# A change to a kernel

A Trainium2 kernel in raw Bass for eight cores. Each change is traced through the code before it is run; then its result is given, and at the end why.

## The inputs

The reference program's inputs, by name, type and shape, before any split over the cores:

~~~text
x: float32 [8, 224, 512]
ctx_1024: float32 [8, 750, 512]
L0_attn_Wq: float32 [512, 512]
L0_attn_Wkv_short: float32 [512, 1024]
L0_attn_Wkv_long: float32 [512, 1024]
L0_attn_Wo: float32 [512, 512]
L0_attn_mix_weight: float32 []
L0_attn_decay_factor: float32 []
L0_xattn_Wq: float32 [512, 512]
L0_xattn_Wkv: float32 [1024, 512]
L0_xattn_Wo: float32 [512, 512]
L0_ffn_router_w: float32 [512, 4]
L0_ffn_router_b: float32 [4]
L0_ffn_wq: float32 [4, 512, 512]
L0_ffn_bq: float32 [4, 512]
L0_ffn_wk: float32 [4, 512, 512]
L0_ffn_bk: float32 [4, 512]
L0_ffn_wv: float32 [4, 512, 512]
L0_ffn_bv: float32 [4, 512]
L0_ffn_wo: float32 [4, 512, 512]
L0_ffn_bo: float32 [4, 512]
~~~

## The kernel

This version passes the check below. Parts that the changes do not touch are left out, as marked.

~~~python
from contextlib import ExitStack
import concourse.bass as bass
from concourse import mybir
ALU = mybir.AluOpType
ACT = mybir.ActivationFunctionType
AX = mybir.AxisListType
F32 = mybir.dt.float32
F32R = mybir.dt.float32r
CORES, L, D, H, E, C = 8, 224, 512, 16, 4, 750
HD = D // H
T = L // 2
QT = L // T
KC = D // 128
M = KC
R = 128 // HD
# ... lines 16 to 22 left out
NST = 2
NPV = 2
SPLIT_ROWS = 3 * HD
DMA = 16
class BankRing:
    def __init__(self, tiles, order, new_sem, name):
        self.tiles, self.at = tiles, {job: i for i, job in enumerate(order)}
# ... lines 30 to 43 left out
class Chain:
    def __init__(self, eng, sem):
        self.eng, self.sem, self.k = eng, sem, 0
    def add(self, ins):
# ... lines 48 to 65 left out
class Stage:
    def __init__(self, name, new_sem, passes, key_tiles, key_size, scale, slots, score_jobs, max_row, rows):
        self.passes, self.kt, self.ks, self.scale, self.slots = passes, key_tiles, key_size, scale, slots
        self.score_jobs, self.max_row, self.rows = score_jobs, max_row, rows
        self.tiles = passes * R * key_tiles
        self.pv_uses = 1 + passes * R
        def s(what):
            return new_sem(f"{name}_{what}")
        self.loaded = s("loaded")
        self.normed = s("normed")
        self.high_ready = s("high_ready")
        self.stack_ready = [s(f"stack_ready{r}") for r in range(R)]
        self.score_ready = s("score_ready")
        self.score_read = s("score_read")
        self.max_turned = s("max_turned")
        self.max_in_stack = s("max_in_stack")
        self.st_ready = s("st_ready")
        self.exp_done = s("exp_done")
        self.p_used = s("p_used")
        self.pv_free = s("pv_free")
        self.dve_chain = s("dve_chain")
        self.o_ready = s("o_ready")
# ... lines 88 to 91 left out
    for job in jobs:
# ... lines 93 to 97 left out
        for j, job in enumerate(jobs):
# ... lines 99 to 111 left out
        mm = pe.matmul(o, a, b, start=(i == 0), stop=(i == len(products) - 1))
    return mm
def pe_channels(pe, ring, job, j, w, xnt, tiles=range(2), half_way=None):
    for c in tiles:
# ... lines 116 to 118 left out
        mm = pe_products(pe, ring.bank(job)[:, c * L:(c + 1) * L],
                         [([part[:, k, m * 128:(m + 1) * 128] for part in w], [part[:, k, :] for part in xnt])
                          for k in range(KC)], half_way if c == 0 else None)
        if c == 1:
            mm.then_inc(ring.ready, 1)
def pe_values(pe, ring, job, t, w, src, size):
    take_bank(pe, ring, job)
    pe_products(pe, ring.bank(job)[0:size, :],
                [([part[:, k, t * size:(t + 1) * size] for part in src], [part[:, k, :] for part in w])
                 for k in range(KC)]).then_inc(ring.ready, 1)
# ... lines 129 to 131 left out
def pe_take_scores(pe, g, n, k):
    if k == 0:
        pe.wait_ge(g.exp_done, n * g.tiles + NST)
    elif k >= NST:
        pe.wait_ge(g.score_read, n * g.score_jobs + (k - NST + 1))
def pe_scores(pe, g, st, n, p, r, j, q_stack, k_stack, rows, decay):
    job = (p * R + r) * (M // 2) + j
    pe_take_scores(pe, g, n, job)
    for a in range(2):
        for q in range(QT):
            o = st[job % NST][0:T, a, q * L:(q + 1) * L]
            mm = pe.matmul(o, q_stack[0:rows, r, 2 * j + a, q * T:(q + 1) * T], k_stack[0:rows, r, 2 * j + a, :],
# ... lines 144 to 147 left out
def pe_turn_maxima(pe, g, n, pv, neg_max, ident):
    pe.wait_ge(g.score_read, (n + 1) * g.score_jobs)
    pe.wait_ge(g.pv_free, n * g.pv_uses + 1)
    for p in range(g.passes):
        for q in range(QT):
            mm = pe.transpose(pv[0][0:H, p * L + q * T:p * L + (q + 1) * T], neg_max[:, p, q, :], ident[0:T, 0:T])
    mm.then_inc(g.max_turned, 1)
def pe_value_products(pe, g, bank, r, t, ones, v, p, with_sums=True):
    for sums in range(1 + with_sums):
        for m in range(M):
            head = R * m + r
            left = ones[0:g.ks, :] if sums else v[0:g.ks, t, head * HD:(head + 1) * HD]
# ... lines 160 to 166 stand in the diff
        if i >= NST:
            fill(i - NST)
        pe.wait_ge(g.exp_done, n * g.tiles + (i + 1))
        if i < g.tiles:
            p, r, t = tiles[i]
            for m in range(M):
                o = st[i % NST][0:g.ks, m // 2, (m % 2) * L:(m % 2 + 1) * L]
                mm = pe.matmul(o, k_stacks[p][0:g.rows[p], r, m, t * g.ks:(t + 1) * g.ks],
                               q_stack[0:g.rows[p], r, m, :], start=True, stop=not decays[p])
# ... lines 176 to 187 stand in the diff
    for r in range(R):
        group_done(q, r)
        mm = pe.matmul(ring.bank(job)[0:T, 0:D // 2], o[:, r, q * T:(q + 1) * T], w[:, r, columns(h)],
                       start=(r == 0), stop=(r == R - 1))
# ... lines 192 to 204 left out
    return slice(h * (D // 2), (h + 1) * (D // 2))
def halves_of_rows():
    return [slice(q, q + 1) for q in range(QT)]
def act_transposed(act, ring, job, j, xnt):
# ... lines 209 to 220 stand in the diff
        c.normalised += 1
        dve.bn_aggr(c.mean_var[:, q, :], c.stats[:, q, 0:groups, :].rearrange("p g s -> p (g s)")
                    ).then_inc(c.root_in, 1)
    veps, root, inv, rstd, step = (t[:, rows] for t in (c.veps, c.root, c.inv, c.rstd, c.step))
    dve.wait_ge(c.root_in, c.normalised)
    chain.add(dve.tensor_scalar(veps, c.mean_var[:, rows, 1], EPS, None, ALU.add))
    dve.wait_ge(c.root_out, c.normalised)
    chain.link(dve.reciprocal(inv, root))
    for q in range(rows.start, rows.stop):
        chain.add(dve.scalar_tensor_tensor(out=c.step[:, q:q + 1], in0=c.inv[:, q:q + 1], scalar=c.veps[:, q:q + 1],
                                           in1=c.inv[:, q:q + 1], op0=ALU.mult, op1=ALU.mult))
    chain.wait()
    chain.link(dve.tensor_scalar(step, step, -0.5, 1.5, ALU.mult, ALU.add))
# ... lines 234 to 238 left out
def dve_maxima(dve, g, st, n, p, r, j, neg_max):
    job = (p * R + r) * (M // 2) + j
    dve.wait_ge(g.score_ready, n * g.score_jobs + (job + 1))
    dve.tensor_reduce(neg_max[:, p, :, M * r + 2 * j:M * r + 2 * j + 2], st[job % NST][0:T, :, 0:2 * L]
                      .rearrange("p a (q n) -> p q a n", q=QT), AX.X, ALU.max, negate=True
                      ).then_inc(g.score_read, 1)
def dve_max_rows(dve, g, n, pv, max_row):
    dve.wait_ge(g.max_turned, n + 1)
    dve.tensor_copy(max_row[:, 0:g.passes, :].rearrange("h p n -> h (p n)"), pv[0][0:H, 0:g.passes * L]
                    ).then_inc(g.pv_free, 1)
def dve_residual(dve, normed, chain, ring, stage, c):
    for q, rows in enumerate(halves_of_rows()):
        for h in range(2):
            job, part = f"{stage}.out{2 * q + h}", c.x_sb[:, q, columns(h)]
            wait_done(dve, ring, job)
            dve.tensor_tensor(part, part, ring.bank(job)[0:T, 0:D // 2], ALU.add).then_inc(ring.freed(job), 1)
            wait_read(dve, ring, job)
            chain.add(dve.bn_stats(c.stats[:, q, h, :], part))
# ... lines 257 to 263 stand in the diff
            group = p * R + r
# ... lines 265 to 270 stand in the diff
                                     in1=bank[:, 0:L], op0=ALU.mult, op1=ALU.mult).then_inc(g.pv_free, 1)
            dve.wait_ge(g.pv_free, 3 + group)
            if p:
                o_chain.link(dve.tensor_tensor(o, o, weighted[:], ALU.add))
def dve_norm_split(dve, g, n, chain, o_chain, pv, recip, weighted, o_split, ahead_of):
    for r in range(R):
        bank = pv[r % NPV]
        ahead_of(r)
        dve.wait_ge(g.p_used, n * g.tiles + ((r + 1) * g.kt + g.slots))
        spans = [slice(0, L)] if r < R - 1 else [slice(q * T, (q + 1) * T) for q in range(QT)]
        for span in spans:
            high, low = o_split[:, 0, r, span], o_split[:, 1, r, span]
            chain.link(dve.reciprocal(recip[:, span], bank[:, L:2 * L][:, span]))
            dve.tensor_tensor(high, recip[:, span], bank[:, span], ALU.mult)
            product = dve.tensor_tensor(weighted[:, span], recip[:, span], bank[:, span], ALU.mult)
# ... lines 286 to 290 left out
            o_chain.link(dve.tensor_tensor(low, weighted[:, span], high.bitcast(F32), ALU.subtract))
def load_max_rows(eng, g, n, q_stack, max_row):
    eng.wait_ge(g.pv_free, n * g.pv_uses + 2)
    for p in range(g.passes):
        row = g.max_row + p
        eng.dma_start(q_stack[row:row + 1, :, :, :].rearrange("o r m n -> o (r m) n").bitcast(F32),
                      max_row[:, p, :].bitcast(F32)).then_inc(g.max_in_stack, DMA)
def load_stack(eng, ready, r, stack, high, low, high_blocks, low_block):
    src = slice(HD * r, HD * (r + 1))
    for block in high_blocks:
        eng.dma_start(stack[HD * block:HD * (block + 1), r, :, :].bitcast(F32), high[src, :, :].bitcast(F32)
                      ).then_inc(ready, DMA)
    eng.dma_start(stack[HD * low_block:HD * (low_block + 1), r, :, :].bitcast(F32), low[src, :, :].bitcast(F32)
# ... lines 304 to 315 left out
class Common:
    def __init__(self, nc, ctx):
        def sb(name, shape, dt=F32):
            return ctx.enter_context(nc.sbuf_tensor(name, shape, dt))
        self.bank_pair = ctx.enter_context(nc.psum_tensor("bank", [128, NA, 512], F32))
        self.bank = [self.bank_pair[:, i, :] for i in range(NA)]
        self.st_all = ctx.enter_context(nc.psum_tensor("st", [128, 2 * NST, 512], F32))
        self.st = [self.st_all[:, 2 * i:2 * i + 2, :] for i in range(NST)]
        self.pv = [ctx.enter_context(nc.psum_tensor(f"pv{i}", [128, 512], F32)) for i in range(NPV)]
# ... lines 325 to 338 left out
        self.router_w, self.router_bias = sb("router_w", [128, KC, E]), sb("router_bias", [T, E])
# ... lines 340 to 342 left out
        self.new_sem = lambda name: ctx.enter_context(nc.semaphore(name))
# ... lines 344 to 346 left out
        self.ones = sb("ones", [128, HD])
# ... lines 348 to 350 left out
        with ExitStack() as raw_scope:
            self.w = raw_scope.enter_context(nc.sbuf_tensor("w", [128, 5, KC, D], F32))
        self.w_split = sb("w_split", [128, 5, KC, D], F32R)
        self.raw_loaded = [ctx.enter_context(nc.semaphore(f"raw_loaded{i}")) for i in range(RAWS)]
        with ExitStack() as first_scope:
            self.w_first = [first_scope.enter_context(nc.sbuf_tensor(f"w_first_{half}", [128, KC, D], F32R))
                            for half in ("high", "low")]
def attentions(nc, c, x_in, a_weights, mix, decay, dist_in, ident_in, ctx_in, x_weights, cos_in, sin_in, rot_in,
               e_weights, router_w, router_b, value_bias):
    with ExitStack() as ctx:
        def sb(name, shape, dt=F32, scope=ctx):
            return scope.enter_context(nc.sbuf_tensor(name, shape, dt))
        new_sem = c.new_sem
        def outs(stage):
            return [f"{stage}.out{i}" for i in range(2 * QT)]
        names_a = ("q", "ks", "kl")
        split_a = [f"a.{name}{j}" for name in names_a for j in range(2)]
        values_a = [f"a.{name}{q}" for name in ("vs", "vl") for q in range(QT)]
        along_scores = ["x.k0", "x.k1", "x.rk0", "x.k2", "x.rk1", "x.k3", "x.rk2", "x.k4"]
        at_turn = ["x.rk3", "x.k5"]
        along_tiles = {0: ["x.rk4", "x.k6"], 2: ["x.rk5", "x.k7"], 4: ["x.rk6"], 6: ["x.rk7"]}
# ... lines 372 to 374 left out
        order = (["a.xnt0", "a.xnt1"] + split_a + values_a + along_scores + at_turn
                 + [job for jobs in along_tiles.values() for job in jobs] + at_join + outs("a") + at_norm
                 + ["x.xnt0", "x.xnt1"] + queries_x + ["x.rq0", "x.rq1"] + at_stack
                 + along_x + ["x.max0"] + outs("x"))
        turned = [job for job in order if job[:3] in ("x.r",) or job[2] == "r"]
# ... lines 380 to 386 stand in the diff
        x_loaded = [new_sem(f"a_x_loaded{q}") for q in range(QT)]
        knobs_loaded, dist_loaded = new_sem("a_knobs_loaded"), new_sem("a_dist_loaded")
        a_w_loaded = {name: new_sem(f"a_w_loaded_{name}") for name in ("q", "ks", "vs", "kl", "vl", "out")}
        x_w_loaded = {name: new_sem(f"x_w_loaded_{name}") for name in ("q", "k", "v", "out")}
        ctx_loaded = new_sem("x_ctx_loaded")
# ... lines 392 to 403 left out
        summed = new_sem("x_summed")
# ... lines 405 to 410 left out
        with ExitStack() as raw_scope:
            ctx_raw = sb("x_ctx", [128, KC, C], F32, raw_scope)
        ctx_low = sb("x_ctx_low", [128, KC, C], F32R)
        with ExitStack() as bias_scope:
            dist, distances = sb("a_dist", [T, QT, L], F32, bias_scope), sb("a_distances", [T, QT, L], F32R, bias_scope)
        q_raw, diagonal, rot = sb("x_q_raw", [128, M, L]), sb("a_diagonal", [T, T], F32R), sb("x_rot", [128, 128])
        q_stack = sb("q_stack", [128, R, M, L], F32R)
        o_sb = sb("o", [128, R, L])
        xnt_rot = sb("xnt_rot", [128, KC * L])
        xnt = xnt_rot[:].rearrange("p (k n) -> p k n", k=KC)
        sin_part = xnt_rot[:].rearrange("p (s n) -> p s n", s=2)
        recip, weighted = sb("recip", [128, L]), sb("weighted", [128, L])
# ... lines 423 to 425 left out
        knobs, alpha = sb("a_knobs", [128, 2]), sb("a_alpha", [128, 2])
        slope, slope_high, is_flat = sb("a_slope", [128, 1]), sb("a_slope_high", [128, 1], F32R), sb("a_is_flat", [128, 1])
        key_scale, exp_scale = sb("a_key_scale", [128, 1]), sb("a_exp_scale", [128, 1])
        with ExitStack() as early_scope:
            w_halves = [[sb(f"a_w_{half}{i}", [128, KC, D], F32R, early_scope) for half in ("high", "low")]
# ... lines 431 to 437 stand in the diff
            high = {name: sb(f"a_{name}_high", [128, M, L], F32R, self_scope) for name in names_a}
            low = {name: sb(f"a_{name}_low", [128, M, L], F32R, self_scope) for name in names_a}
            k_stacks = [sb(f"a_k_stack{p}", [128, R, M, L], F32R, self_scope) for p in range(2)]
            vs = [sb(f"a_v{p}", [T, QT, D], F32, self_scope) for p in range(2)]
        ctx_high = sb("x_ctx_high", [128, KC, C], F32R)
        v = sb("x_v", [CK, CKT, D])
        q_high = sb("x_q_high", [128, M, L], F32R)
        k_stack = sb("x_k_stack", [128, R, M, C], F32R)
        a_w = {name: w[:, i, :, :] for i, name in enumerate(("q", "ks", "kl", "out"))} | {
            name: w_values[name][:] for name in w_values}
        x_w = {name: w[:, i, :, :] for name, i in (("k", 4), ("q", 0), ("v", 1), ("out", 2))}
        x_high, x_low = ({name: c.w_split[:, i, :, :] for name, i in places}
                         for places in ((("k", 2), ("v", 4)), (("k", 4), ("v", 1))))
        split_weights = ["ks", "kl", "vs", "vl"]
        a_w_parts = {name: w_halves[i % 2] for i, name in enumerate(split_weights)}
        split_behind = {None: "ks", "a.q1": "kl", "a.ks1": "vs", "a.kl1": "vl"}
        decays = [(diagonal, distances), None]
# ... lines 455 to 458 left out
        p_x, pair_space = spaces[:x.slots], spaces[x.slots:x.slots + 2]
        x_pairs = x.tiles // 2 - 1
        def x_adds(i):
            return (group_tiles - 1) * (i // group_tiles) + max(1, i % group_tiles)
        def rotated(job):
            j = int(job[-1])
            if job[3] == "q":
                part = slice(2 * j, 2 * j + 2)
                cos_j, sin_j = (t[:, 0:L].unsqueeze(1).broadcast_to([128, 2, L]) for t in (cos, sin))
                return q_raw[:, part, :], q_high[:, part, :], cos_j, sin_j, 2 * L
# ... lines 469 to 474 left out
        def steps_of(job):
            return [(job, k) for k in range(1 if job[2] == "r" else KC)]
        def spread(jobs, places):
            steps = [step for job in jobs for step in steps_of(job)]
            return [steps[i * len(steps) // places:(i + 1) * len(steps) // places] for i in range(places)]
        beside_a = spread(along_scores, jobs_a)
# ... lines 481 to 485 left out
        for i in range(R * group_tiles):
            x_order.append(("tile", i))
            left = jobs_x - first_mixed
            jobs = [("job", first_mixed + k) for k in range(i * left // mixed_tiles, (i + 1) * left // mixed_tiles)
# ... lines 490 to 492 left out
            issued = first_mixed + min(i + 1, mixed_tiles) * left // mixed_tiles
# ... lines 494 to 509 left out
        def _(sp):
# ... lines 511 to 533 left out
            for r in range(R):
                load_stack(sp, a.stack_ready[r], r, q_stack, high["q"], low["q"], *Q_BLOCKS)
                load_stack(sp, a.stack_ready[r], r, k_stacks[0], high["ks"], low["ks"], *K_BLOCKS)
            sp.wait_ge(long_ready[R - 1], DMA * long_loads)
            load(a_w["out"], a_weights["out"], a_w_loaded["out"])
            load_max_rows(sp, a, 0, q_stack, max_row)
# ... lines 540 to 545 left out
            sp.wait_ge(a.p_used, a.tiles + a.slots)
# ... lines 547 to 549 left out
            sp.wait_ge(low_ready, len(context_keys))
# ... lines 551 to 553 left out
            for r in range(R):
                load_stack(sp, x.stack_ready[r], r, q_stack, q_high, q_raw, *Q_BLOCKS)
            for r in range(R):
# ... lines 557 to 560 left out
                sp.dma_start(q_stack[x.max_row:x.max_row + 1, r, :, :].bitcast(F32),
# ... lines 562 to 566 left out
        def _(pool):
            pool.memset(c.eps[:], EPS).then_inc(c.eps_set, 1)
            pool.memset(c.nothing[:], 0.0).then_inc(c.nothing_set, 1)
            pool.memset(c.ones[:], 1.0).then_inc(constants_set, 1)
            pool.memset(one_row[:], 1.0).then_inc(constants_set, 1)
            pool.wait_ge(constants_set, 2)
            pool.memset(k_stacks[1][SPLIT_ROWS:SPLIT_ROWS + 1, :, :, :].bitcast(F32), 0.0
# ... lines 574 to 576 left out
            for r in range(R):
                load_stack(pool, long_ready[r], r, k_stacks[1], high["kl"], low["kl"], *K_BLOCKS)
# ... lines 579 to 582 left out
                pool.tensor_tensor(raw, raw, cos_j, ALU.mult).then_inc(cos_ready, 1)
            def split_sum(job):
                raw, high_part, _, _, _ = rotated(job)
                done = turned.index(job) + 1
                pool.wait_ge(summed, done)
# ... lines 588 to 599 stand in the diff
            for job in turned_queries:
                cosines(job)
            for i in range(2 * x_pairs):
                r, t = divmod(i, group_tiles)
                if t == 0:
                    continue
                total, p_i = pair_space[r % len(pair_space)][0:CK], p_x[i % x.slots][0:CK]
                pool.wait_ge(x.exp_done, 2 * (i + 1))
# ... lines 608 to 611 left out
                pool.tensor_tensor(total, p_x[(i - 1) % x.slots][0:CK] if t == 1 else total, p_i, ALU.add
                                   ).then_inc(pair_added, 1)
        @block.scalar
        def _(act):
            act.sem_inc(a.exp_done, NST)
            def evacuate(job):
# ... lines 618 to 623 left out
                if stage == "a" and what in names_a:
                    if what == "ks":
                        act.wait_ge(bias_ready, 1)
                    act.activation(high[what][:, 2 * j:2 * j + 2, :].rearrange("p c n -> p (c n)"),
                                   bank[:, 0:2 * L], ACT.Identity,
                                   scale=key_scale[:, 0:1] if what == "ks" else 1.0).then_inc(a.high_ready, 1)
                    return
                if stage == "a":
                    to, source = vs[what == "vl"][:, j, :], bank[0:T, :]
                elif what == "v":
                    to, source = v[:, j, :], bank[0:CK, :]
                elif what == "q":
                    to, source = q_raw[:, 2 * j:2 * j + 2, :].rearrange("p c n -> p (c n)"), bank[:, 0:2 * L]
# ... lines 637 to 654 left out
            def round_context(tiles):
                for k in tiles:
                    act.copy(ctx_high[:, k, :], ctx_raw[:, k, :]).then_inc(ctx_rounded, 1)
            for job in split_a:
                evacuate(job)
                round_behind(job)
                if job == "a.kl0":
                    act.wait_ge(x_w_loaded["k"], DMA)
                    act.wait_ge(a_w_split, split_weights.index("kl") + 1)
# ... lines 664 to 674 left out
            act.activation(alpha[:, 0:1], knobs[:, 0:1], ACT.Exp, scale=-1.0).then_inc(mix_in, 1)
            evacuate_all(along_scores + at_turn)
            def behind_exps(i):
                evacuate_all(along_tiles.get(i - NST, ()))
                k, rest = divmod(i - 7, 2)
# ... lines 680 to 687 stand in the diff
            evacuate_all(at_norm)
            act.wait_ge(summed, len(context_keys))
            evacuate_all(["x.xnt0", "x.xnt1"] + queries_x)
            for job in turned_queries:
                raw, high_part, _, _, _ = rotated(job)
                act.wait_ge(summed, turned.index(job) + 1)
# ... lines 694 to 697 left out
            for i in range(x.tiles):
                act.wait_ge(x.p_used, i + 1)
                if 0 <= i - x.slots < 2 * x_pairs:
                    act.wait_ge(pair_added, x_adds(i - x.slots))
                p_banks, st_banks = (p_x[i % x.slots][0:CK].rearrange("p (a b) n -> p a (b n)", a=2),
                                     c.st[tile_slot(i)][0:CK, :, 0:2 * L])
                if i < mixed_tiles:
                    for h in range(2):
                        act.wait_ge(x.st_ready, 2 * i + h + 1)
                        act.activation(p_banks[:, h, :], st_banks[:, h, :], ACT.Exp, scale=x.scale
                                       ).then_inc(x.exp_done, 1)
                else:
                    act.wait_ge(x.st_ready, 2 * (i + 1))
                    act.activation(p_banks, st_banks, ACT.Exp, scale=x.scale).then_inc(x.exp_done, 2)
                if i in first_weight_at:
                    k = first_weight_at.index(i)
# ... lines 714 to 717 left out
        def _(dve):
            chain = Chain(dve, a.dve_chain)
            dve.sem_inc(a.pv_free, 1)
            def sin_half(job):
                j = turned.index(job)
                _, _, _, sin_j, size = rotated(job)
                wait_done(dve, ring, job)
                if j >= 2:
                    dve.wait_ge(summed, j - 1)
                dve.tensor_tensor(blocks(sin_part[:, j % 2, 0:size], job), blocks(ring.bank(job)[:, 0:size], job),
                                  sin_j, ALU.mult).then_inc(ring.freed(job), 1)
            def rotate(job):
                j = turned.index(job)
# ... lines 731 to 733 left out
                dve.tensor_tensor(raw, raw, blocks(sin_part[:, j % 2, 0:size], job), ALU.add).then_inc(summed, 1)
# ... lines 735 to 745 left out
            def prepare_bias():
# ... lines 747 to 755 left out
                chain.link(dve.tensor_copy(key_scale[:], exp_scale[:]))
                chain.link(dve.reciprocal(exp_scale[:], key_scale[:]))
                dve.tensor_scalar(exp_scale[:], exp_scale[:], a.scale, None, ALU.mult).then_inc(bias_ready, 1)
# ... lines 759 to 763 left out
            def split_behind_job(job):
                if job in split_behind:
                    name = split_behind[job]
                    high_part, low_part = a_w_parts[name]
                    dve.wait_ge(a_w_rounded, split_weights.index(name) + 1)
# ... lines 769 to 774 left out
            for i, job in enumerate(split_a):
                name, part = job[2:-1], slice(2 * int(job[-1]), 2 * int(job[-1]) + 2)
                dve.wait_ge(a.high_ready, i + 1)
                dve.scalar_tensor_tensor(
                    out=low[name][:, part, :].rearrange("p c n -> p (c n)"), in0=ring.bank(job)[:, 0:2 * L],
                    scalar=key_scale[:, 0:1] if name == "ks" else 1.0,
# ... lines 781 to 789 left out
            for k in range(KC):
# ... lines 791 to 793 left out
            fed = [[job for job, _ in steps if job in turned] for steps in beside_a]
            for i in range(jobs_a):
                dve_maxima(dve, a, c.st, 0, i // (R * M // 2), i // (M // 2) % R, i % (M // 2), c.neg_max)
# ... lines 797 to 800 left out
            dve_max_rows(dve, a, 0, c.pv, max_row)
            dve.wait_ge(mix_in, 1)
            chain.link(dve.tensor_scalar(alpha[:, 0:1], alpha[:, 0:1], 1.0, None, ALU.add))
            chain.link(dve.reciprocal(alpha[:, 0:1], alpha[:, 0:1]))
            chain.link(dve.tensor_scalar(alpha[:, 1:2], alpha[:, 0:1], -1.0, 1.0, ALU.mult, ALU.add))
            for job in fed[-2]:
                rotate(job)
            rotate_all(fed[-1] + at_turn)
            def rotations(group):
# ... lines 810 to 816 stand in the diff
            for job in turned_queries:
                rotate(job)
            for i, job in enumerate(turned_queries):
                raw, high_part, _, _, _ = rotated(job)
                dve.wait_ge(q_high_ready, i + 1)
                dve.tensor_tensor(raw, raw, high_part.bitcast(F32), ALU.subtract).then_inc(q_low_ready, 1)
            def invert(group, span):
                if group < R - 1:
                    dve.wait_ge(sums_taken, group + 1)
                else:
                    dve.wait_ge(x.p_used, x.tiles + x.slots)
                if group:
                    dve.wait_ge(x.pv_free, group)
                dve.reciprocal(recip[:, span], c.pv[group % NPV][:, L:2 * L][:, span]).then_inc(x.o_ready, 1)
            def divide(group):
                dve.wait_ge(x.o_ready, len(halves) * (group + 1))
                dve.tensor_tensor(o_sb[:, group, :], recip[:], c.pv[group % NPV][:, 0:L], ALU.mult
# ... lines 834 to 860 left out
            for q, half in enumerate(halves):
                invert(R - 1, half)
                dve.wait_ge(x.o_ready, len(halves) * (R - 1) + (q + 1))
                dve.tensor_tensor(o_sb[:, R - 1, half], recip[:, half], c.pv[(R - 1) % NPV][:, half], ALU.mult
# ... lines 865 to 867 left out
        def _(pe):
            pe.sem_inc(a.p_used, a.slots)
            pe.sem_inc(x.p_used, x.slots)
# ... lines 871 to 876 left out
            def step(job, k):
                j, bank = int(job[-1]), ring.bank(job)
                if k == 0:
                    if job == "x.k0":
                        pe.wait_ge(ctx_split, KC)
                        pe.wait_ge(x_w_split["k"], 1)
                    if job == "x.v0":
                        pe.wait_ge(x_w_split["v"], KC)
# ... lines 885 to 897 left out
                elif job[2] == "k":
                    m, part = j // 2, slice((j % 2) * HALF, (j % 2 + 1) * HALF)
                    m, part = j // 2, slice((j % 2) * (C - CHUNK), (j % 2) * (C - CHUNK) + CHUNK)
                    last = k == KC - 1
# ... lines 902 to 904 left out
                else:
                    last = k == KC - 1
# ... lines 907 to 911 left out
            def steps(jobs):
                for job in jobs:
                    for _, k in steps_of(job):
                        step(job, k)
            def idle(bank, products):
                pe_keep_busy(pe, c, bank, products)
            def tokens(g, stage, between, behind):
                pe_transpose(pe, ring, [f"{stage}.xnt{j}" for j in range(2)], g.normed, c.xn, c.ident,
                             lambda: idle(c.pv[0], between))
                idle(c.pv[0], behind)
# ... lines 922 to 926 left out
            for job in split_a:
# ... lines 928 to 931 left out
                else:
                    pe.wait_ge(xnt_split, 1)
                    pe.wait_ge(a_w_split, split_weights.index(name) + 1)
                    pe_channels(pe, ring, job, j, a_w_parts[name], xnt_parts)
            for job in values_a:
                name, j = job[2:-1], int(job[-1])
                pe.wait_ge(a_w_split, split_weights.index(name) + 1)
                pe_values(pe, ring, job, j, a_w_parts[name], xnt_parts, T)
            pe.wait_ge(bias_ready, 3)
            for i in range(jobs_a):
# ... lines 942 to 944 left out
                pe_scores(pe, a, c.st, 0, p, r, j, q_stack, k_stacks[p], SPLIT_ROWS, decays[p])
                for job, k in beside_a[i]:
                    step(job, k)
            pe_turn_maxima(pe, a, 0, c.pv, c.neg_max, c.ident)
# ... lines 949 to 956 stand in the diff
                for h in range(2):
                    pe_output_part(pe, ring, "a", q, h, a_w["out"], o_sb,
                                   lambda q, r: pe.wait_ge(a.o_ready, r + 1))
            steps(at_norm)
            idle(c.pv[0], 3)
# ... lines 962 to 965 left out
            steps(turned_queries + at_stack)
            idle(c.pv[0], 6)
            def score_job(k):
# ... lines 969 to 974 left out
                if job_slot(k) == spare:
                    for job in along_x[-1], "x.max0":
                        wait_read(pe, ring, job)
                    done = [i for what, i in x_order[:x_order.index(("job", k))] if what == "turn" and i]
                    if done:
                        pe.wait_ge(turn_read, done[-1])
                for h in range(2):
                    mm = pe.matmul(job_banks(k)[0:T, h, 0:CHUNK],
                                   q_stack[0:SPLIT_ROWS, r, m, q * T:(q + 1) * T],
                                   k_stack[0:SPLIT_ROWS, r, m, h * (C - CHUNK):h * (C - CHUNK) + CHUNK],
# ... lines 985 to 988 left out
            def turn(r):
# ... lines 990 to 992 left out
                else:
                    issued = [k for what, k in x_order[:x_order.index(("turn", r))] if what == "job"]
# ... lines 995 to 1001 left out
            def score_tile(i):
                r, t = divmod(i, group_tiles)
                if i == 0:
                    idle(c.pv[0], 6)
# ... lines 1006 to 1009 left out
                elif i == mixed_tiles:
                    pe.wait_ge(x.score_read, slot_user(NST - 1, jobs_x) + 1)
                elif i > mixed_tiles:
                    pe.wait_ge(x.exp_done, 2 * (i - 1))
                for m in range(M):
                    if 0 < i < mixed_tiles and m % 2 == 0:
                        pe.wait_ge(x.exp_done, 2 * (i - 1) + m // 2 + 1)
# ... lines 1017 to 1021 left out
            def value_tile(i):
                r, t = divmod(i, group_tiles)
                pe.wait_ge(x.exp_done, 2 * (i + 1))
# ... lines 1025 to 1027 left out
            def sum_tiles(r):
                pe.wait_ge(pair_added, x_adds(min((r + 1) * group_tiles, 2 * x_pairs) - 1))
                for m in range(M):
                    mm = pe.matmul(c.pv[r % NPV][HD * m:HD * (m + 1), L:2 * L], c.ones[0:CK, :],
                                   pair_space[r % len(pair_space)][0:CK, m, :], start=False, stop=(r < R - 1),
                                   skip_group_check=True)
# ... lines 1034 to 1074 left out
def experts(nc, c, weights, bq_in, bk_in, bo_in, out):
    with ExitStack() as ctx:
        def sb(name, shape, dt=F32):
            return ctx.enter_context(nc.sbuf_tensor(f"e_{name}", shape, dt))
        def new_sem(name):
            return c.new_sem(f"e_{name}")
# ... lines 1081 to 1083 left out
        slots = 3
        scale = 0.5
# ... lines 1086 to 1110 left out
        st_ready, exp_done, p_used = new_sem("st_ready"), new_sem("exp_done"), new_sem("p_used")
# ... lines 1112 to 1120 left out
        p_sb = sb("p", [128, slots, R, 2, L])
        o_split = sb("o_split", [128, 2, 2, M, L], F32R)
        recip = sb("recip", [128, L])
# ... lines 1124 to 1173 left out
        def _(act):
# ... lines 1175 to 1199 left out
            def exps(e, i):
                n = turns * e + i
                act.wait_ge(st_ready, n + 1)
                if n >= slots:
                    act.wait_ge(p_used, 2 * (n - slots + 1))
                act.activation(p_sb[0:T, n % slots].rearrange("p r a n -> p r (a n)"), c.st_all[0:T, :, 0:2 * L],
                               ACT.Exp, bias=mask[:, e, i % QT:i % QT + 1], scale=scale).then_inc(exp_done, 1)
            for b in range(2):
                act.wait_ge(c.turned, b + 1)
                act.copy(halves_of_banks(xnt[:, 0, :, :])[:, b, :], c.st[0][:, b, 0:2 * L]).then_inc(split_high, 1)
            round_weight(0, 1)
            for b in range(2):
                act.wait_ge(split, b + 1)
                act.copy(halves_of_banks(raw[:])[:, b, :], c.st[0][:, b, 0:2 * L]).then_inc(raw_ready, 1)
# ... lines 1214 to 1255 left out
        def _(dve):
# ... lines 1257 to 1268 left out
            for q in range(QT):
                ins = dve.tensor_tensor(logits[:, :, q:q + 1], c.pv[1][0:T, q * E:(q + 1) * E].unsqueeze(2),
# ... lines 1271 to 1305 left out
            def max_rows(e, pair):
                dve.wait_ge(max_turned, pairs * e + pair + 1)
                dve.tensor_copy(max_row[:, pair, :], c.pv[0][:, 0:L]).then_inc(max_copied, 1)
# ... lines 1309 to 1314 left out
            def add_output(e, q):
# ... lines 1316 to 1319 left out
                dve.scalar_tensor_tensor(out=c.x_sb[:, q, :], in0=ring.bank(job)[0:T, :],
                                         scalar=gate[:, e, q:q + 1], in1=c.x_sb[:, q, :],
                                         op0=ALU.mult, op1=ALU.add).then_inc(ring.freed(job), 1)
            def divide(e, m):
                bank = c.pv[m % NPV]
                high, low = o_split[:, e % 2, 0, m, :], o_split[:, e % 2, 1, m, :]
                pair, a = divmod(m, 2)
                dve.wait_ge(p_used, 2 * (turns * e + QT * (pair + 1) - 1) + a + 1)
# ... lines 1328 to 1332 left out
            def divide_last(k):
# ... lines 1334 to 1336 left out
                dve.wait_ge(p_used, 2 * (turns * last + QT * (pair + 1) - 1) + a + 1)
# ... lines 1338 to 1342 left out
            dve.tensor_copy(gate_rows[:].rearrange("e q n -> e (q n)"), c.pv[1][0:E, 0:L]).then_inc(gates_copied, 1)
# ... lines 1344 to 1371 left out
        def _(pe):
# ... lines 1373 to 1377 left out
            def wait_weight(e, i):
                if (e, i) != (0, 0):
                    pe.wait_ge(w_ready, WEIGHT_ORDER.index((e, i)))
            def do(job):
# ... lines 1382 to 1388 left out
                wait_weight(e, ["q", "k", "v", "out"].index(what))
# ... lines 1390 to 1396 left out
            def scores(e, j):
                pair, q = divmod(j, QT)
                n = turns * e + j
                if j == 0:
# ... lines 1401 to 1404 left out
                    if e:
                        pe.wait_ge(exp_done, n)
                else:
                    pe.wait_ge(score_read, n)
                for a in range(2):
                    m = 2 * pair + a
                    for r in range(R):
                        pe.matmul(c.st_all[0:T, r, a * L:(a + 1) * L],
                                  qk["q"][rows_of(r), e % 2, m, q * T:(q + 1) * T],
                                  qk["k"][rows_of(r), e % 2, m, :], start=(a == 0), stop=False,
                                  skip_group_check=True)
# ... lines 1416 to 1431 left out
            def score_tile(e, i):
# ... lines 1433 to 1437 left out
                else:
                    pe.wait_ge(exp_done, n)
                if t == 0 and pair:
                    pe.wait_ge(max_copied, pairs * (e + 1))
                for a in range(2):
                    m = 2 * pair + a
                    for r in range(R):
                        pe.matmul(c.st_all[0:T, r, a * L:(a + 1) * L],
                                  qk["k"][rows_of(r), e % 2, m, t * T:(t + 1) * T],
                                  qk["q"][rows_of(r), e % 2, m, :], start=(a == 0), stop=False,
                                  skip_group_check=True)
                for a in range(2):
                    for r in range(R):
                        mm = pe.matmul(c.st_all[0:T, r, a * L:(a + 1) * L], picks[rows_of(r), 2 * pair + a, :],
                                       max_row[rows_of(r), pair, :], start=False, stop=True,
                                       skip_group_check=True)
                mm.then_inc(st_ready, 1)
            def value_tile(e, i):
# ... lines 1456 to 1461 left out
                pe.wait_ge(exp_done, n + 1)
                for a in range(2):
                    m = 2 * pair + a
                    g = M * e + m
                    if t == 0 and e == last and pair:
                        pe.wait_ge(last_divided, m - NPV + 1)
                    elif t == 0 and g >= NPV:
                        pe.wait_ge(o_ready, g - NPV + 1)
                    for sums in range(2):
                        for r in range(R):
                            head = R * m + r
                            left = c.ones[0:T, :] if sums else v[:, e % 2, t, head * HD:(head + 1) * HD]
# ... lines 1474 to 1476 left out
                    mm.then_inc(p_used, 1)
# ... lines 1478 to 1573 left out
def kernel(**inputs):
# ... lines 1575 to 1581 left out
        for core in range(CORES):
# ... lines 1583 to 1586 left out
    def get(name):
        return np.asarray(inputs[name])
# ... lines 1589 to 1639 left out
~~~

## The check

Each version is built for the chip and then run in the instruction-level simulator with its race detector on. The run must end, and the outputs must be finite and agree with the reference within bounds. A version can fail by a data race, a semaphore race, a deadlock, NaN or inf, wrong values, a read of memory that it has not written, or a refusal by the build. The simulator fills memory that was never written with NaN and refuses most reads of bytes that still belong to an earlier tile.

## Change 1, to the kernel above

~~~diff
--- before.py
+++ after.py
@@ -160,7 +160,7 @@
             mm = pe.matmul(bank[HD * m:HD * (m + 1), sums * L:(sums + 1) * L], left, p[0:g.ks, m, :],
                            start=(t == 0 and not sums), stop=(t == g.kt - 1), skip_group_check=True)
     mm.then_inc(g.p_used, 1)
-def pe_attend(pe, g, n, st, pv, ones, q_stack, k_stacks, vs, p_sb, decays, fill):
+def pe_attend(pe, g, n, st, pv, ones, q_stack, k_stacks, vs, p_tiles, decays, fill, groups_added, added, summed):
     pe.wait_ge(g.max_in_stack, DMA * g.passes * (n + 1))
     tiles = [(p, r, t) for p in range(g.passes) for r in range(R) for t in range(g.kt)]
     for i in range(g.tiles + NST):
@@ -176,12 +176,22 @@
                 if decays[p]:
                     mm = attention_bias(decays[p], o, pe, t)
             mm.then_inc(g.st_ready, 1)
+        if i >= 2 * NST and i % NST == 0:
+            group = (i - 2 * NST) // g.kt
+            if group < groups_added:
+                pe.wait_ge(added, group + 1)
+                for m in range(M):
+                    mm = pe.matmul(pv[group % NPV][HD * m:HD * (m + 1), L:2 * L], ones[0:g.ks, :],
+                                   p_tiles[(i - 2 * NST) % g.slots][0:g.ks, m, :], start=False, stop=True,
+                                   skip_group_check=True)
+                mm.then_inc(summed, 1)
         if i >= NST:
-            p, r, t = tiles[i - NST]
-            group = p * R + r
+            pas, r, t = tiles[i - NST]
+            group = pas * R + r
             if t == 0:
                 pe.wait_ge(g.pv_free, n * g.pv_uses + max(2, group + 1))
-            pe_value_products(pe, g, pv[group % NPV], r, t, ones, vs[p], p_sb[:, (i - NST) % g.slots, :, :])
+            pe_value_products(pe, g, pv[group % NPV], r, t, ones, vs[pas], p_tiles[(i - NST) % g.slots],
+                              group >= groups_added)
 def pe_output_part(pe, ring, stage, q, h, w, o, group_done):
     job = f"{stage}.out{2 * q + h}"
     take_bank(pe, ring, job)
@@ -209,12 +219,15 @@
     wait_done(act, ring, job)
     act.copy(xnt[:, 2 * j:2 * j + 2, :].rearrange("p c n -> p (c n)"), ring.bank(job)[:, 0:2 * L]
              ).then_inc(ring.freed(job), 1)
-def act_exps(act, g, n, st, p_sb, scale_of, behind):
+def act_exps(act, g, n, st, p, scale_of, behind, groups_added, added, summed):
     for i in range(g.tiles):
         behind(i)
         act.wait_ge(g.st_ready, n * g.tiles + (i + 1))
         act.wait_ge(g.p_used, n * g.tiles + (i + 1))
-        act.activation(p_sb[0:g.ks, i % g.slots, :, :].rearrange("p (a b) n -> p a (b n)", a=2),
+        group = (i - g.slots) // g.kt
+        if 0 <= group < groups_added:
+            act.wait_ge(added if i % g.kt else summed, group + 1)
+        act.activation(p[i % g.slots][0:g.ks].rearrange("p (a b) n -> p a (b n)", a=2),
                        st[i % NST][0:g.ks, :, 0:2 * L], ACT.Exp, scale=scale_of(i)).then_inc(g.exp_done, 1)
 def dve_scale_rows(dve, chain, c, rows, groups):
     for q in range(rows.start, rows.stop):
@@ -257,7 +270,7 @@
         chain.wait()
         dve_scale_rows(dve, chain, c, rows, 2)
         dve_norm_rows(dve, normed, c, rows)
-def dve_norm_groups(dve, g, chain, pv, recip, weighted, o_sb, factors, ahead_of):
+def dve_norm_groups(dve, g, chain, pv, recip, weighted, o_sb, factors, ahead_of, groups_added, summed):
     o_chain = Chain(dve, g.o_ready)
     for p in range(g.passes):
         for r in range(R):
@@ -265,6 +278,8 @@
             bank = pv[group % NPV]
             ahead_of(group)
             dve.wait_ge(g.p_used, (group + 1) * g.kt + g.slots)
+            if group < groups_added:
+                dve.wait_ge(summed, group + 1)
             chain.link(dve.reciprocal(recip[:], bank[:, L:2 * L]))
             o = o_sb[:, r, :]
             dve.scalar_tensor_tensor(out=weighted[:] if p else o, in0=recip[:], scalar=factors[p],
@@ -380,7 +395,7 @@
         context_keys, turned_queries = ([job for job in turned if job[3] == what] for what in "kq")
         ring = BankRing(c.bank, order, new_sem, "ax")
         jobs_a, jobs_x = 2 * R * M // 2, H * QT
-        a = Stage("a", new_sem, 2, QT, T, float(HD) ** -0.5, 3, jobs_a, SPLIT_ROWS, [SPLIT_ROWS + 1, SPLIT_ROWS + 2])
+        a = Stage("a", new_sem, 2, QT, T, float(HD) ** -0.5, 4, jobs_a, SPLIT_ROWS, [SPLIT_ROWS + 1, SPLIT_ROWS + 2])
         x = Stage("x", new_sem, 1, CKT, CK, 1.0, 4, jobs_x, SPLIT_ROWS, [SPLIT_ROWS + 1])
         a_loads, long_loads, x_loads = 6, 3, 6
         long_ready = [new_sem(f"a_long_ready{r}") for r in range(R)]
@@ -431,7 +446,10 @@
                         for i in range(2)]
             xnt_parts = [sb(f"a_xnt_{half}", [128, KC, L], F32R, early_scope) for half in ("high", "low")]
         cos, sin = sb("x_cos", [128, C]), sb("x_sin", [128, C])
-        p_sb = sb("p", [128, a.slots, M, L])
+        p_sb = sb("p", [128, a.slots - 1, M, L])
+        p_a = [p_sb[:, i, :, :] for i in range(a.slots - 1)] + [q_raw[:]]
+        a_groups = a.tiles // a.kt - 1
+        a_added, a_summed = new_sem("a_pair_added"), new_sem("a_pair_summed")
         k_raw, k_high = sb("x_k_raw", [128, M, C]), sb("x_k_high", [128, M, C], F32R)
         with ExitStack() as self_scope:
             w_values = {name: sb(f"a_w_{name}", [128, KC, D], F32, self_scope) for name in ("vs", "vl")}
@@ -588,12 +606,25 @@
                 pool.tensor_copy(high_part, raw).then_inc(x.high_ready, 1)
                 pool.wait_ge(x.high_ready, done)
                 pool.tensor_tensor(raw, raw, high_part.bitcast(F32), ALU.subtract).then_inc(low_ready, 1)
+            def add_pair(group):
+                i = a.kt * group
+                pool.wait_ge(a.exp_done, NST + i + a.kt)
+                pool.wait_ge(a.p_used, a.slots + i + 1)
+                first, second = (p_a[(i + t) % a.slots][0:T] for t in range(a.kt))
+                pool.tensor_tensor(first, first, second, ALU.add).then_inc(a_added, 1)
             cosines(context_keys[0])
             for job, following in zip(context_keys, context_keys[1:] + [None]):
+                if following == context_keys[-1]:
+                    add_pair(0)
                 if following:
                     cosines(following)
+                else:
+                    add_pair(1)
                 split_sum(job)
+            for group in range(2, a_groups - KC):
+                add_pair(group)
             for k in range(KC):
+                add_pair(a_groups - KC + k)
                 pool.wait_ge(x_w_rounded["v"], k + 1)
                 pool.tensor_tensor(x_low["v"][:, k, :], x_w["v"][:, k, :], x_high["v"][:, k, :].bitcast(F32),
                                    ALU.subtract).then_inc(x_w_split["v"], 1)
@@ -680,8 +711,8 @@
                 if 0 <= k < KC and not rest:
                     act.wait_ge(x_w_loaded["v"], DMA)
                     act.copy(x_high["v"][:, k, :], x_w["v"][:, k, :]).then_inc(x_w_rounded["v"], 1)
-            act_exps(act, a, 0, c.st, p_sb, lambda i: exp_scale[0:T, 0:1] if i < a.tiles // 2 else a.scale,
-                     behind_exps)
+            act_exps(act, a, 0, c.st, p_a, lambda i: exp_scale[0:T, 0:1] if i < a.tiles // 2 else a.scale,
+                     behind_exps, a_groups, a_added, a_summed)
             evacuate_all(at_join)
             act_roots(act, c, halves_of_rows())
             act.activation(table_fetched[:], c.ident[0:T, 0:1], ACT.Exp)
@@ -810,7 +841,8 @@
                 for tile, jobs in along_tiles.items():
                     if tile // a.kt == group:
                         rotate_all(jobs)
-            dve_norm_groups(dve, a, chain, c.pv, recip, weighted, o_sb, (alpha[:, 0:1], alpha[:, 1:2]), rotations)
+            dve_norm_groups(dve, a, chain, c.pv, recip, weighted, o_sb, (alpha[:, 0:1], alpha[:, 1:2]), rotations,
+                            a_groups, a_summed)
             dve_residual(dve, x.normed, chain, ring, "a", c)
             for job in turned_queries:
                 sin_half(job)
@@ -949,8 +981,8 @@
             steps(at_turn)
             pe.wait_ge(constants_set, 3)
             pe.wait_ge(a_rows_set, 2 * DMA)
-            pe_attend(pe, a, 0, c.st, c.pv, c.ones, q_stack, k_stacks, vs, p_sb, decays,
-                      lambda i: steps(along_tiles.get(i, ())))
+            pe_attend(pe, a, 0, c.st, c.pv, c.ones, q_stack, k_stacks, vs, p_a, decays,
+                      lambda i: steps(along_tiles.get(i, ())), a_groups, a_added, a_summed)
             steps(at_join)
             pe.wait_ge(a_w_loaded["out"], DMA)
             for q in range(QT):
~~~

### Trace

1. The diff, hunk by hunk.
 - `pe_attend`: `p_tiles` replaces `p_sb`. A new sum matmul into `pv[group % NPV][.., L:2*L]` waits on `added` and increments `summed`. `with_sums` becomes `group >= groups_added`.
 - `act_exps`: a list of tiles, and one more wait on `added` or `summed`.
 - `dve_norm_groups`: a wait on `summed` per group.
 - Stage `a`: slots 3 to 4.
 - `p_sb` has `a.slots - 1` slots, `p_a` appends `q_raw`, and two semaphores `a_added`, `a_summed` are new.
 - Pool: `add_pair` calls are placed among `cosines`, `split_sum` and the `x_low["v"]` loop.
 - The call sites pass the new arguments.

2. Constants. T = 112, QT = 2, R = M = KC = 4. Stage `a` has passes 2, kt 2, 2·4·2 = 16 tiles, slots 4, so `a_groups = 16 // 2 - 1` = 7 and groups 0 to 6 are added. `p_sb` stays at 3 slots, so the space does not grow. `q_raw` is [128, 4, 224] fp32, the shape of a slot.

3. PSUM arithmetic of the new sums. Does `start=False` add to stale data? For group 0 the value matmul at t=0 has `start=(t == 0 and not sums)`, which is True per m, at partitions 32m. The Trainium skill's PSUM page says such a matmul clears the bits of the whole 2 KiB bank on the quadrants it writes. Columns 224 to 447 then have clear bits, and the later sum matmul overwrites. Group 0's sum goes to `pv[0]` at i=4, before group 2's value tile at i=6. The result is right.

4. Slot reuse. Exp i waits for `p_used >= i + 1`; with the initial 4 that means value tile i-4 is done. At i=4, `group` = 0 and i % 2 = 0, so it waits for `summed >= 1`, the PE's read of the first slot. At i=5 it waits for `added >= 1`, Pool's read of the second slot. At i=15 the group is 5. `add_pair(0)` waits for `exp_done >= 4`, tiles 0 and 1 written, and `p_used >= 5`, value tile 0 read, before it overwrites tile 0. Its second operand is only read. These orders hold.

5. PE trips. At i=2 it runs `fill(0)`, scores of tile 2 and value tile 0. At i=4 it runs `fill(2)`, scores of tile 4, then `pe.wait_ge(added, 1)`, the sums, `summed` = 1, and value tile 2. At i=16 the group is 6. In terms of exps alone, `add_pair(0)` can be satisfied by i=4: tiles 0 and 1 need nothing of the new semaphores, and value tile 0 went out at i=2.

6. Does Pool reach `add_pair(0)` in time? `along_scores`, `at_turn` and `along_tiles` give context keys rk0 to rk7 in that order, so `context_keys[-1]` is `x.rk7`. The test `if following == context_keys[-1]` is first true with job = rk6. Before it, the trip with job = rk5 has run `cosines(rk6)` and `split_sum(rk5)`. So `add_pair(0)` stands behind both on Pool's queue, which the Trainium skill's PSUM page calls strict FIFO.

7. What does `split_sum(rk5)` wait for? `done = turned.index(job) + 1` is 6, and `pool.wait_ge(summed, done)` takes the semaphore `x_summed` to 6. Its increments come from DVE: `dve.tensor_tensor(raw, raw, blocks(sin_part...)).then_inc(summed, 1)` in `rotate`, one per turned job. The sixth is rk5.

8. Where does DVE rotate rk5? Before stage a's groups DVE handles the jobs of `fed` and `at_turn`, which reach rk3. Then `rotations(group)` rotates `along_tiles` entries with `tile // a.kt == group`: tile 0 (rk4) at group 0, tile 2 (rk5) at group 1, tile 4 (rk6) at group 2, tile 6 (rk7) at group 3. `rotations` runs as `ahead_of(group)`, at the head of each group.

9. What stands before `ahead_of(1)` on DVE? Group 0's body: `dve.wait_ge(g.p_used, 6)`, then the new `dve.wait_ge(summed, group + 1)`, which is `a_summed >= 1`. That increment is on the PE's sum matmul at i=4, behind `pe.wait_ge(added, 1)`, which only Pool's `add_pair(0)` can meet.

10. The chain closes on printed lines: Pool's `add_pair(0)` is behind `split_sum(rk5)`; that needs DVE's `rotate(rk5)` in group 1; DVE is held in group 0 by `a_summed >= 1`; PE is held at i=4 by `a_added >= 1`. None can move. Could another increment open it? `a_added` has one writer, `add_pair`, and `a_summed` one, the PE sums. `rotate_all`'s body is left out, but it is handed only the jobs of the current group, so at group 0 it receives rk4 and k6, not rk5.

11. A second cycle runs through `cosines(rk6)`. It multiplies `raw` in place, so it has to follow the PE's rotation job rk6, if that job reads `raw`. `fill(i - NST)` puts rk6 at i=6, and PE is stopped at i=4. The wait of `cosines` and the rk step are among lines left out, so this cycle stays inferred and the one in step 10 carries the verdict.

12. Remaining places. `q_raw` as fourth slot: the printed writers of `q_raw` in stage x come after `at_norm` and the context sums, well after stage a's exps. `add_pair` is a Pool operation on SBUF only, which is legal. `add_pair(3..6)` interleaved with `x_w_rounded["v"]`: `k, rest = divmod(i - 7, 2)` rounds part 0 behind exp 7, part 3 behind exp 13. `add_pair(3)` needs tiles 6 and 7, and `add_pair(4)` follows the wait for part 0, issued ahead of exp 7; nothing is circular there.

13. Weighing. The numbers, PSUM bits and slot guards look sound, and no unordered access was found before i=4. The cycle of step 10 does not depend on timing: it is met on every schedule when PE, DVE, Pool and then ACT (exp 4 waits for `a_summed >= 1`) stop. The forecast is a hang in the first groups of self-attention.

Verdict before the run: it deadlocks (chance of passing: 4 in 100).

### Result

The version failed with a data race.

~~~text
RaceCondition: Single-core race (core 0)
READ(a_distances) without proper synchronization with prior op WRITE(x_q_raw) which is Activation instruction #37, but this READ is only synchronized with Activation instructions through #36.
Prior Instruction I-460 : ACT Activation wait:S[a_p_used]>=4 out=[dt.float32@x_q_raw_set:[[896, 112], [1, 896]]] in=[dt.float32@st_set+1024:[[2048, 112], [512, 2], [1, 448]], 0, dt.float32@a_exp_scale_set:[[1, 112], [1, 1]], 0] func=ActivationFunctionType.Exp  update:S[a_exp_done]++1
Current Instruction I-2093 :  PE Matmult out=[dt.float32@st_set:[[2048, 112], [1, 224]]] in=[dt.float32r@a_distances_set:[[448, 112], [1, 224]], dt.float32r@a_diagonal_set:[[112, 112], [1, 112]]] start_tensor_calc=False stop_tensor_calc=True tile_size=(128, 128) tile_position=(0, 0) 
~~~

## Trying a fix

Exp I-460 waits for `a_p_used` 4 and writes `x_q_raw`, slot 3, so it is exp 3. I-2093 is the PE's bias matmul reading `a_distances`. `bias_scope` closes before `q_raw` is allocated: its 896 floats lie over `dist` and `distances`, 448 each, while `decays[0]` reads `distances` up to tile 7. The `+ [q_raw[:]]` set this off. Slot 3 needs space dead by then: `high["q"]` has the shape and was copied into `q_stack` before the scores; of the later tensors in `attentions` only `x_v` covers it. Step 10's cycle is cured too. `add_pair(0)` must precede `split_sum(rk5)`; likewise pair 1 must precede `split_sum(rk6)`, and pair 2 `split_sum(rk7)`, since each rotation stands behind the previous group's `a_summed` on DVE; pair 1 must also precede `cosines(rk7)`, since the PE issues rk7 in `fill(6)`, behind its own wait for `added` 2 at i=6.

~~~diff
--- before.py
+++ after.py
@@ -448,5 +448,4 @@
         cos, sin = sb("x_cos", [128, C]), sb("x_sin", [128, C])
         p_sb = sb("p", [128, a.slots - 1, M, L])
-        p_a = [p_sb[:, i, :, :] for i in range(a.slots - 1)] + [q_raw[:]]
         a_groups = a.tiles // a.kt - 1
         a_added, a_summed = new_sem("a_pair_added"), new_sem("a_pair_summed")
@@ -458,4 +457,5 @@
             k_stacks = [sb(f"a_k_stack{p}", [128, R, M, L], F32R, self_scope) for p in range(2)]
             vs = [sb(f"a_v{p}", [T, QT, D], F32, self_scope) for p in range(2)]
+        p_a = [p_sb[:, i, :, :] for i in range(a.slots - 1)] + [high["q"][:, :, :].bitcast(F32)]
         ctx_high = sb("x_ctx_high", [128, KC, C], F32R)
         v = sb("x_v", [CK, CKT, D])
@@ -615,12 +615,12 @@
             cosines(context_keys[0])
             for job, following in zip(context_keys, context_keys[1:] + [None]):
-                if following == context_keys[-1]:
-                    add_pair(0)
+                if following in context_keys[-2:]:
+                    add_pair(context_keys[-2:].index(following))
                 if following:
                     cosines(following)
                 else:
-                    add_pair(1)
+                    add_pair(2)
                 split_sum(job)
-            for group in range(2, a_groups - KC):
+            for group in range(3, a_groups - KC):
                 add_pair(group)
             for k in range(KC):
~~~

No space is added. Exp 3 follows the stack loads through the PE's scores and `st_ready`; `x_v` is written only after the value tiles. Pair 0 now needs only rk5 on the PE, issued by `fill(2)` before the wait at i=4; pairs 1 and 2 follow `fill(4)` and `fill(6)` the same way. Pairs 3 to 6 keep their places. The left-out waits of `cosines` and the left-out job lists remain the risk, and the odds stay favourable. Chance of passing: 82 in 100.

The patched version passed the check.

The run confirms the new slot 3 and the new `add_pair` order together, neither hunk alone, and not on a chip. The patch cures the race; slot 3 and pairs of groups 0 to 6 stay. "Pair 0 now needs only rk5 on the PE" is false: `split_sum(rk4)` also needs DVE, and `add_pair(0)` exp 1 and value tile 0. That "only `x_v` covers it", that the PE's scores wait for the stack loads, and the need to precede `cosines(rk7)` rest on left-out lines.

## Why change 1 failed

The deciding rule is scoped reuse, which comes from the code: a tensor allocated after a closed scope may take its bytes, so its writes must be ordered against other instructions' reads and writes of what lay on the same bytes. PE's wait for `exp_done >= 5` before tile 4 counts the initial 2, so it covers exps 0 to 2 only.

Before the change, `q_raw` was first written by `evacuate_all(... queries_x)`, after every self-attention exp and hence every bias read. A chip would be harmed too: the Trainium skill's overview calls unsynchronised access to the same memory a real hazard, and nothing keeps exp 3 from overwriting the distances before tile 4 reads them.

The trace in hindsight. Step 12 cleared the fourth slot wrongly. Its line "the printed writers of `q_raw` in stage x come after `at_norm`" is true, but it checked only later users under that name and never asked whose bytes the tensor occupies. Step 2 likewise compared only shapes. The closed `bias_scope` and `decays = [(diagonal, distances), None]` pointed to the overlap. Step 12 also says that part 0 is rounded "behind exp 7" and part 3 "behind exp 13", but `behind(i)` runs ahead of exp i, as the step's own later "ahead of exp 7" has it. Step 13's "slot guards look sound" was false for slot 3, and its ranking overlooked that tile 4's bias is issued before `pe.wait_ge(added, 1)`, where the hang would begin.

The cycle of steps 6 to 10 recounts correctly, but the race was reported first, so no run showed the hang. The patched version does not have it: it issues `add_pair(0)` in the trip of rk5, ahead of `cosines(rk6)` and `split_sum(rk5)`, and `add_pair(1)` in the trip of rk6, ahead of `cosines(rk7)` and `split_sum(rk6)`.

To carry over. When a change gives an existing buffer an earlier use, find which closed scopes its bytes came from, and check that the last read or write of those earlier tensors is ordered before the new first write. Clearing the later users of the buffer's own name is not enough.
